# A change to a kernel

A Trainium2 kernel in Tile. Each change is traced through the code before it is run; then its result is given, and at the end why.

## The inputs

The reference program's inputs, by name, type and shape:

~~~text
L0_attn_inputs: float32 [1, 2048, 1024]
L0_attn_conv_w: float32 [3, 1024, 768]
L0_attn_conv_b: float32 [768]
L0_attn_wq: float32 [256, 16, 64]
L0_attn_bq: float32 [16, 64]
L0_attn_wk: float32 [256, 16, 64]
L0_attn_bk: float32 [16, 64]
L0_attn_wv: float32 [256, 16, 64]
L0_attn_bv: float32 [16, 64]
L0_attn_wo: float32 [16, 64, 256]
L0_attn_bo: float32 [256]
L0_attn_proj_w: float32 [256, 1024]
L0_attn_proj_b: float32 [1024]
L0_ffn_weight: float32 [1024, 1024]
L0_ffn_bias: float32 [1024]
L0_ffn_gate_w: float32 [8, 1024]
L0_ffn_in_channel_scale: float32 [8, 1024]
L0_ffn_out_channel_scale: float32 [8, 1024]
~~~

## The kernel

This version passes the check below.

~~~python
from contextlib import ExitStack
import concourse.bass as bass
import concourse.tile as tile
from concourse import mybir
from concourse.bass import ds, ts
from concourse.masks import make_identity
from concourse._compat import with_exitstack
F32 = mybir.dt.float32
F32R = mybir.dt.float32r
DRAM = bass.MemoryType.DRAM
AF = mybir.ActivationFunctionType
ALU = mybir.AluOpType
AX = mybir.AxisListType
PSUM = bass.MemoryType.PSUM
P = 128
NB = 512
EPS = 1e-5
NEG_INF = -1.0e9
@with_exitstack
def kernel_body(
    ctx: ExitStack,
    tc: tile.TileContext,
    x: bass.AP,
    conv_w: bass.AP,
    conv_b: bass.AP,
    wq: bass.AP,
    bq: bass.AP,
    wk: bass.AP,
    bk: bass.AP,
    wv: bass.AP,
    bv: bass.AP,
    wo: bass.AP,
    bo: bass.AP,
    proj_w: bass.AP,
    proj_b: bass.AP,
    weight_t: bass.AP,
    bias: bass.AP,
    gate_t: bass.AP,
    ics: bass.AP,
    ocs: bass.AP,
    out: bass.AP,
):
    nc = tc.nc
    T, D = x.shape
    E = ics.shape[0]
    W, HE = wq.shape
    DH = 64
    NT = T // P
    DC = D // P
    NW = conv_w.shape[0]
    WC = W // P
    NHP = HE // P
    NG = T // NB
    BPG = NB // P
    NH2 = D // NB
    QC = 32
    QSCALE = 1.0 / (DH**0.5)
    def pool(stack, name, bufs, **kw):
        return stack.enter_context(tc.tile_pool(name=name, bufs=bufs, reuse_waits="tile", **kw))
    const = pool(ctx, "const", 1)
    spill = pool(ctx, "spill", 1, space=DRAM)
    small = pool(ctx, "small", 4)
    banks = {n: pool(ctx, f"ps_{n}", 2, space=PSUM) for n in ("mm", "acc", "tr", "sm")}
    def bank(kind, shape, name):
        return banks[kind].tile(shape, F32, name=name, tag=kind)
    fw = pool(ctx, "fw", 1)
    tables = fw.tile([P, NB], F32R, name="tables")
    assert NH2 == 2 and 16 * E == P
    hbias = fw.tile([P, D], F32, name="hbias")
    b1 = ctx.enter_context(ExitStack())
    cwp = pool(b1, "cwp", 6)
    ve = pool(b1, "ve", 1)
    wins = b1.enter_context(ExitStack())
    xwp = pool(wins, "xwp", 2, side="right")
    ring = b1.enter_context(ExitStack())
    sw = pool(ring, "sw1", 1, side="right").tile([P, DC, D], F32R, name="sw")
    xring = pool(ring, "xring", 8, side="right")
    xnp = pool(ring, "xnp", 3, side="right")
    x1 = {}
    def load_x(t):
        x1[t] = xring.tile([P, D], F32, name=f"x1_{t}", tag="x1")
        nc.sync.dma_start(out=x1[t], in_=x[ts(t, P), :])
    def pin(ins):
        tc.keep_in_program_order(ins)
    ident = const.tile([P, P], F32, name="ident")
    make_identity(nc, ident)
    nhalf = const.tile([P, 1], F32, name="nhalf")
    nc.gpsimd.memset(nhalf, -0.5)
    gate_sb = const.tile([P, DC, QC], F32, name="gate_sb")
    nc.gpsimd.memset(gate_sb, 0.0)
    fold = const.tile([P, E], F32, name="fold")
    lower = const.tile([P, 1], F32, name="lower")
    sides = const.tile([P, 1], F32, name="sides")
    def small_constants():
        nc.vector.tensor_copy(fold, ident[:, 0:E])
        for j in range(1, 4):
            nc.vector.tensor_tensor(fold, fold, ident[:, ds(j * QC, E)], ALU.add)
        half = ident.rearrange("p (g h j) -> p g h j", g=4, h=2)[:, :, 1, :]
        nc.vector.tensor_reduce(lower, half, AX.XY, ALU.add)
        nc.vector.tensor_scalar(sides, lower, -2.0, 1.0, ALU.mult, ALU.add)
    def table_loads(tmp):
        raw = tmp[:, 0, 0:NB]
        for n, src in enumerate((ics, ocs)):
            for h in range(NH2):
                nc.gpsimd.dma_start(
                    out=raw[ts(2 * n + h, QC), :],
                    in_=src[:, ts(h, NB)].unsqueeze(0).broadcast_to([4, E, NB]),
                )
        return raw
    def lower_terms(raw):
        nc.vector.tensor_scalar(raw, raw, lower, None, ALU.mult)
    def table_terms(raw, upper):
        nc.vector.scalar_tensor_tensor(tables, upper.bitcast(F32), sides, raw, ALU.mult, ALU.add)
    conv_b_sb = const.tile([P, NW], F32, name="conv_b_sb")
    bq_sb = const.tile([P, NHP], F32, name="bq_sb")
    bk_sb = const.tile([P, NHP], F32, name="bk_sb")
    bv_sb = const.tile([P, NHP], F32, name="bv_sb")
    bo_sb = const.tile([P, WC], F32, name="bo_sb")
    def normalize(dst, src, name, pinned=False, on_vector=False):
        sums_of(dst, src, name, pinned, on_vector)()
    def sums_of(dst, src, name, pinned=False, on_vector=False):
        stats = small.tile([P, NH2, 6], F32, name=f"st_{name}", tag="stats")
        for h in range(NH2):
            ins = nc.vector.bn_stats(out=stats[:, h, :], in_=src[:, ts(h, NB)])
            if pinned:
                pin(ins)
        mv = small.tile([P, 2], F32, name=f"mv_{name}", tag="mv")
        nc.vector.bn_aggr(out=mv, in_=stats)
        rstd = small.tile([P, 1], F32, name=f"rs_{name}", tag="rstd")
        nc.vector.tensor_scalar(rstd, mv[:, 1:2], EPS, None, ALU.add)
        nc.gpsimd.tensor_tensor(rstd, rstd, nhalf, ALU.pow)
        if on_vector:
            def by_vector():
                for h in range(on_vector):
                    cols = ts(h, D // on_vector)
                    nc.vector.tensor_scalar(dst[:, cols], src[:, cols], mv[:, 0:1], rstd, ALU.subtract, ALU.mult)
            return by_vector
        shift = small.tile([P, 1], F32, name=f"sh_{name}", tag="shift")
        nc.gpsimd.tensor_scalar(shift, mv[:, 0:1], rstd, -1.0, ALU.mult, ALU.mult)
        return lambda: nc.scalar.activation(dst, src, AF.Identity, bias=shift, scale=rstd)
    class Ffn:
        def __init__(self, name, sw, work, xnp, first, end, row, ahead, after, between, beside, kept=1, leave=None):
            self.behind = False
            self.kept, self.leave = kept, leave or (lambda t, h: None)
            self.name, self.sw, self.work, self.xnp, self.first, self.end = name, sw, work, xnp, first, end
            self.row, self.ahead, self.after, self.between, self.beside = row, ahead, after, between, beside
            self.xns, self.xnTs, self.lgps, self.routs, self.rTs, self.oscs, self.ys = ({} for _ in range(7))
        def norm(self, t, pinned=False, on_vector=False):
            for n in range(t, min(t + 2, self.end)):
                self.ahead(n)
            self.norm_sums(t, pinned, on_vector)()
        def norm_sums(self, t, pinned=False, on_vector=False):
            self.xns[t] = self.xnp.tile([P, D], F32, name=f"xn_{self.name}_{t}", tag="xn")
            return sums_of(self.xns[t], self.row(t), f"{self.name}_{t}", pinned, on_vector)
        def add_bias(self, t):
            nc.gpsimd.dma_start(out=self.row(t), in_=hbias, accum_op=ALU.add)
        def transpose(self, t, copies=(nc.scalar.copy, nc.scalar.copy)):
            xn = self.xns.pop(t)
            xnT = self.work.tile([P, DC, P], F32, name=f"xnT_{self.name}_{t}", tag="xnT", bufs=3)
            for h, copy in enumerate(copies):
                tr = bank("tr", [P, 4, P], f"tr_{self.name}_{t}_{h}")
                for c in range(4):
                    nc.tensor.transpose(tr[:, c, :], xn[:, ts(4 * h + c, P)], ident)
                copy(xnT[:, 4 * h : 4 * h + 4, :], tr)
            self.xnTs[t] = xnT
        def gate(self, t):
            xnT = self.xnTs[t]
            lgp = bank("sm", [P, P], f"lgp_{self.name}_{t}")
            for c in range(DC):
                nc.tensor.matmul(
                    lgp[ts(c % 4, QC), :],
                    lhsT=gate_sb[:, c, :],
                    rhs=xnT[:, c, :],
                    start=(c < 4),
                    stop=(c >= DC - 4),
                )
            lgs = small.tile([P, P], F32, name=f"lgs_{self.name}_{t}", tag="lgs", bufs=2)
            nc.scalar.copy(lgs, lgp)
            self.lgps[t] = lgs
        def route(self, t, beside=lambda: None):
            lg = bank("sm", [P, E], f"lg_{self.name}_{t}")
            nc.tensor.matmul(lg, lhsT=self.lgps.pop(t), rhs=fold, start=True, stop=True)
            nmax = small.tile([P, 1], F32, name=f"nm_{self.name}_{t}", tag="nmax")
            nc.vector.tensor_reduce(nmax, lg, AX.X, ALU.max, negate=True)
            rout = small.tile([P, E], F32, name=f"ro_{self.name}_{t}", tag="rout")
            rsum = small.tile([P, 1], F32, name=f"rsum_{self.name}_{t}", tag="rsum")
            nc.scalar.activation(rout, lg, AF.Exp, bias=nmax, accum_out=rsum)
            beside()
            nc.vector.reciprocal(rsum, rsum)
            rhl = small.tile([P, 8, 2, E], F32R, name=f"rhl_{self.name}_{t}", tag="rhl")
            copies = rout.unsqueeze(1).broadcast_to([P, 8, E])
            nc.vector.tensor_scalar(rhl[:, :, 0, :], copies, rsum, None, ALU.mult)
            nc.vector.scalar_tensor_tensor(
                rhl[:, :, 1, :], copies, rsum, rhl[:, :, 0, :].bitcast(F32), ALU.mult, ALU.subtract
            )
            self.routs[t] = rhl
        def turn(self, t):
            rt = bank("sm", [P, P], f"rt_{self.name}_{t}")
            nc.tensor.transpose(rt, self.routs.pop(t).bitcast(F32).rearrange("p a b e -> p (a b e)"), ident)
            rT = small.tile([P, P], F32R, name=f"rT_{self.name}_{t}", tag="rT", bufs=2)
            nc.vector.tensor_copy(rT, rt)
            self.rTs[t] = rT
        def scale(self, t, copy=nc.scalar.copy, out=False, lows=(nc.gpsimd, nc.gpsimd)):
            xnT, rT = self.xnTs.pop(t), self.rTs[t]
            yhl = self.work.tile([P, 2, DC, P], F32R, name=f"y_{self.name}_{t}", tag="y")
            scs = [bank("tr", [P, 4, P], f"is_{self.name}_{t}_{h}") for h in range(NH2)]
            for c in range(4):
                for h, sc in enumerate(scs):
                    nc.tensor.matmul(
                        sc[:, c, :],
                        lhsT=tables[ts(h, QC), ts(c, P)],
                        rhs=rT[ts(h, QC), :],
                        start=True,
                        stop=True,
                    )
            if out:
                self.out_scale(t)
            for h, sc in enumerate(scs):
                y = xnT[:, 4 * h : 4 * h + 4, :]
                nc.vector.tensor_tensor(y, y, sc, ALU.mult)
                yh, yl = (yhl[:, n, 4 * h : 4 * h + 4, :] for n in range(2))
                copy(yh, y)
                lows[h].tensor_tensor(yl, y, yh.bitcast(F32), ALU.subtract)
            self.ys[t] = yhl
        def out_scale(self, t):
            rT = self.rTs.pop(t)
            osc = self.work.tile([P, D], F32, name=f"os_{self.name}_{t}", tag="osc")
            pos = [bank("acc", [P, NB], f"po_{self.name}_{t}_{h}") for h in range(NH2)]
            for h, po in enumerate(pos):
                rows = ts(NH2 + h, QC)
                nc.tensor.matmul(po, lhsT=rT[rows, :], rhs=tables[rows, :], start=True, stop=True)
            for h, po in enumerate(pos):
                nc.scalar.mul(osc[:, ts(h, NB)], po, 0.5)
            self.oscs[t] = osc
        def main(self, t, *halves, beside={}, apart=DC):
            y, xrow = self.ys[t], self.row(t)
            pms = {h: bank("mm", [P, NB], f"pm_{self.name}_{t}_{h}") for h in halves}
            for c, h in [(c, h) for c in range(apart) for h in halves] + [
                (c, h) for h in halves for c in range(apart, DC)
            ]:
                if h == halves[0] and c in beside:
                    beside[c]()
                for n in range(2):
                    ins = nc.tensor.matmul(
                        pms[h],
                        lhsT=y[:, n, c, :],
                        rhs=self.sw[:, c, ts(h, NB)],
                        start=(c == 0 and n == 0),
                        stop=(c == DC - 1 and n == 1),
                    )
                    if self.behind:
                        pin(ins)
                        self.behind = False
                if c == DC - 1:
                    o, xt = self.oscs[t][:, ts(h, NB)], xrow[:, ts(h, NB)]
                    nc.vector.tensor_tensor(pms[h], pms[h], o, ALU.mult)
                    nc.vector.tensor_tensor(xt, xt, pms[h], ALU.add)
                    self.leave(t, h)
            if NH2 - 1 in pms:
                del self.ys[t], self.oscs[t]
        def fill(self):
            a = self.first
            return [
                lambda: [(self.norm(t, t > a), self.add_bias(t)) for t in range(a, a + 3)],
                lambda: self.on(self.transpose, a),
                lambda: self.on(self.gate, a),
                lambda: (self.on(self.route, a), self.on(self.transpose, a + 1)),
                lambda: (self.on(self.turn, a), self.on(self.gate, a + 1)),
                lambda: self.scale(a, out=True),
                lambda: (self.on(self.route, a + 1), self.on(self.transpose, a + 2)),
                lambda: (self.on(self.turn, a + 1), self.norm(a + 3, True), self.add_bias(a + 3)),
            ]
        def on(self, stage, t, *more):
            if self.first <= t < self.end:
                stage(t, *more)
        def run(self, first):
            self.behind = first > self.first
            for t in range(first, self.end):
                if t + 2 not in self.lgps:
                    self.on(self.gate, t + 2)
                if t + 1 < self.end:
                    self.scale(t + 1, out=True)
                self.main(t, 0, beside={DC // 2: lambda: self.on(self.route, t + 2)})
                self.on(self.transpose, t + 3)
                self.on(self.between, t - 2)
                self.on(self.norm, t + 4, t < self.kept)
                self.on(self.add_bias, t + 4)
                self.main(t, 1, beside={DC // 2: lambda: self.on(self.turn, t + 2)})
                self.on(self.after, t - 1)
                self.beside(t)
    NK = 8
    SCALES = (1.0, -2.0 / 9, -2.0 / 9, 1.0 / 90, 1.0 / 90, 1.0 / 180, 1.0 / 180, 1.0)
    PAIRS = ((1, 2), (3, 4), (5, 6))
    QT = 3 * P // 6
    NQ = -(-T // 6)
    TRIPLES = -(-NT // 3)
    SIZES = [min(QT, NQ - n * QT) for n in range(TRIPLES)]
    ROW = QT + 1
    LEFT, RIGHT = 5 * ROW - 1, QT
    AT = (LEFT, *(j * ROW for j in range(6)), 1)
    KEPT = (TRIPLES - 2, TRIPLES - 1)
    win_dram = [spill.tile([P, DC, 6 * ROW], F32, name=f"win_{n}") for n in range(KEPT[0])]
    x2, x2ns, xws = {}, {}, {}
    V = {k: ve.tile([P, DC, NQ], F32, name=f"v_{k}", tag=f"v{k}") for k in (0, NK - 1)}
    def next_x(t):
        if t not in x1:
            load_x(t)
    def window(n):
        if n not in xws:
            xws[n] = xwp.tile([P, DC, 6 * ROW], F32, name=f"xw_{n}", tag="xw")
            if SIZES[n] < QT:
                rows6 = xws[n].rearrange("p c (k q) -> p c k q", q=ROW)
                nc.gpsimd.memset(rows6[:, :, :, SIZES[n] - 1 :], 0.0)
            else:
                nc.gpsimd.memset(xws[n][:, :, 2 * ROW - 1 :: ROW], 0.0)
            if n == 0:
                nc.gpsimd.memset(xws[n][:, :, LEFT : LEFT + 1], 0.0)
        return xws[n]
    def norm_x2(t):
        x2_sums(t)()
    def x2_sums(t):
        xn = x2ns[t] = xnp.tile([P, D], F32, name=f"x2n_{t}", tag="xn")
        x2[t] = spill.tile([P, D], F32, name=f"x2_{t}")
        nc.sync.dma_start(out=x2[t], in_=x1[t])
        return sums_of(xn, x1.pop(t), f"x2_{t}", on_vector=2 * (t + 1 == NT))
    def transpose_x2(t):
        xn = x2ns.pop(t)
        n, third = divmod(t, 3)
        xw = window(n)
        at = third * P
        head = -at % 6
        tail = (at + P) % 6
        for h in range(DC // 4):
            tr = bank("acc", [P, 4, P], f"tr2_{t}_{h}")
            for c in range(4):
                nc.tensor.transpose(tr[:, c, :], xn[:, ts(4 * h + c, P)], ident)
            rows6 = xw[:, 4 * h : 4 * h + 4, :].rearrange("p c (k q) -> p c k q", q=ROW)
            q, whole = (at + head) // 6, (P - head - tail) // 6
            copy = nc.scalar.copy
            copy(
                rows6[:, :, :, ds(q, whole)],
                tr[:, :, head : P - tail].rearrange("p c (q k) -> p c k q", k=6),
            )
            if head:
                copy(rows6[:, :, 6 - head : 6, q - 1], tr[:, :, 0:head])
            if tail:
                copy(rows6[:, :, 0:tail, q + whole], tr[:, :, P - tail : P])
        if third == 2 or t + 1 == NT:
            end_transform(n, 0)
        if third == 0 and n > 0:
            nc.gpsimd.tensor_copy(xws[n - 1][:, :, RIGHT : RIGHT + 1], xw[:, :, 0:1])
            if n - 1 not in KEPT:
                store_window(n - 1)
        if t == NT - 3:
            window(TRIPLES - 1)
        if third == 2 and n + 1 < TRIPLES:
            nc.gpsimd.tensor_copy(window(n + 1)[:, :, LEFT : LEFT + 1], xw[:, :, LEFT + QT : LEFT + ROW])
    def tokens(xw, n):
        return [xw[:, :, ds(at, SIZES[n])] for at in AT]
    def columns(k, n):
        return V[k][:, :, ds(n * QT, SIZES[n])]
    def end_transform(n, k, pinned=False):
        d = tokens(xws[n], n)
        a, b, c, e = (d[0], d[2], d[4], d[6]) if k == 0 else (d[7], d[5], d[3], d[1])
        v = columns(k, n)
        kept = pin if pinned else lambda ins: None
        kept(nc.vector.tensor_tensor(v, c, b, ALU.subtract))
        kept(nc.vector.scalar_tensor_tensor(v, v, 5.25, a, ALU.mult, ALU.add))
        kept(nc.vector.tensor_tensor(v, v, e, ALU.subtract))
    def store_window(n):
        end_transform(n, NK - 1)
        nc.sync.dma_start(out=win_dram[n], in_=xws[n])
    def load_window(n, pl):
        xws[n] = pl.tile([P, DC, 6 * ROW], F32, name=f"xl_{n}", tag="xw")
        nc.scalar.dma_start(out=xws[n], in_=win_dram[n])
    VT = 3
    def transform(n, k, tf, into=columns):
        _, d1, d2, d3, d4, d5, d6, _ = tokens(xws[n], n)
        a, b = into(k, n), into(k + 1, n)
        tmp = tf.tile([P, DC, QT], F32, name=f"vt_{n}_{k}", tag="vt", bufs=VT)[:, :, 0 : SIZES[n]]
        f, even, odd, last = {
            1: (-4.25, 1.0, 1.0, 1.0),
            3: (-5.0, 0.25, 4.0, 0.5),
            5: (-1.25, 4.0, 0.25, 2.0),
        }[k]
        nc.vector.scalar_tensor_tensor(a, d4, f, d2, ALU.mult, ALU.add)
        nc.vector.scalar_tensor_tensor(a, a, even, d6, ALU.mult, ALU.add)
        nc.vector.scalar_tensor_tensor(tmp, d3, f, d1, ALU.mult, ALU.add)
        nc.vector.scalar_tensor_tensor(tmp, d5, odd, tmp, ALU.mult, ALU.add)
        nc.vector.scalar_tensor_tensor(b, tmp, -last, a, ALU.mult, ALU.add)
        nc.vector.scalar_tensor_tensor(a, tmp, last, a, ALU.mult, ALU.add)
    WORDER = [*range(2 * WC, NW), *range(2 * WC)]
    def beside(t):
        if t >= NT - 3:
            for i in (2 * (t - NT + 3), 2 * (t - NT + 3) + 1):
                load_g(WORDER[i], 0, pinned=True)
    gs, us, ms = {}, {}, {}
    def load_g(w, *taps, pinned=False):
        for j in taps:
            gs[w, j] = cwp.tile([P, DC, P], F32, name=f"g_{w}_{j}", tag="cw")
            ins = nc.sync.dma_start(out=gs[w, j], in_=conv_w[w, :, j])
            if pinned:
                pin(ins)
    qkv_dram = [spill.tile([P, T], F32, name=f"qkv_{w}") for w in range(NW)]
    def taps_begin(w, ks, up):
        b = up.tile([P, DC, P], F32, name=f"u_{w}_{ks[1]}", tag=f"u{ks[1]}")
        us.setdefault(w, {})[ks[1]] = b
        if ks[0] == 1:
            pin(nc.gpsimd.dma_start(out=b, in_=conv_w[w, :, 0]))
            nc.gpsimd.dma_start(out=b, in_=conv_w[w, :, 2], accum_op=ALU.add)
        else:
            four, one = (2, 0) if ks[0] == 3 else (0, 2)
            nc.scalar.mul(b, gs[w, four], 4.0)
            nc.gpsimd.dma_start(out=b, in_=conv_w[w, :, one], accum_op=ALU.add)
    def taps_end(w, ks, up):
        a = us[w][ks[0]] = up.tile([P, DC, P], F32, name=f"u_{w}_{ks[0]}", tag=f"u{ks[0]}")
        b = us[w][ks[1]]
        f = 1.0 if ks[0] == 1 else 2.0
        pin(nc.vector.scalar_tensor_tensor(a, gs[w, 1], f, b, ALU.mult, ALU.add))
        pin(nc.vector.scalar_tensor_tensor(b, gs[w, 1], -f, b, ALU.mult, ALU.add))
    turns = iter(range(NW * NK))
    accs = {}
    FIRST = 4 * QT
    def product_columns(w, k, uk, lo, hi):
        if (w, k) not in accs:
            accs[w, k] = bank(("mm", "acc")[next(turns) // 2 % 2], [P, NQ], f"cv_{w}_{k}")
        for c in range(DC):
            nc.tensor.matmul(
                accs[w, k][:, lo:hi],
                lhsT=uk[:, c, :],
                rhs=V[k][:, c, lo:hi],
                start=(c == 0),
                stop=(c == DC - 1),
            )
    def product(w, k, uk, mp):
        product_columns(w, k, uk, FIRST if (w, k) in accs else 0, NQ)
        acc = accs.pop((w, k))
        m = ms.setdefault(w, {})
        m[k] = mp.tile([P, NQ], F32, name=f"m_{w}_{k}", tag=f"m{k}", bufs=NW if k in (0, NK - 1) else 1)
        if k == 1:
            nc.scalar.activation(m[k], acc, AF.Identity, bias=conv_b_sb[:, w : w + 1], scale=SCALES[k])
        else:
            nc.scalar.mul(m[k], acc, SCALES[k])
    def conv_ends(mp, tf, up, xs):
        at0 = KEPT[0] * QT
        y6 = mp.tile([P, NQ, 6], F32, name="kept", tag="y6", bufs=1).rearrange("p q j -> p (q j)")
        kept = y6[:, 0 : 2 * DC * (NQ - at0)].rearrange("p (k c q) -> p k c q", k=2, c=DC)
        def aside(k, n):
            return kept[:, k - 5, :, ds(n * QT - at0, SIZES[n])]
        jobs = [
            *((n, k) for n in KEPT for k in (1, 3, 5)),
            *((n, k) for n in range(KEPT[0]) for k in (1, 3)),
        ]
        loads = {(KEPT[0], 5): (1, xwp), (KEPT[1], 5): (2, xwp), (0, 3): (3, xs)}
        load_window(0, xs)
        begun = WORDER[0]
        taps_begin(begun, PAIRS[2], up)
        for at in range(2 * NW):
            last, i = divmod(at, NW)
            w = WORDER[i]
            product(w, last * (NK - 1), gs[w, 2 * last], mp)
            if at == 0:
                for n in KEPT:
                    end_transform(n, NK - 1, True)
            if not last:
                load_g(w, 2)
                if w == begun:
                    taps_begin(w, PAIRS[0], up)
                    taps_begin(w, PAIRS[1], up)
            elif i == 0:
                load_g(w, 1)
            elif i < 4:
                load_g(WORDER[1], (1, 2, 0)[i - 1])
            share = len(jobs) * at // (2 * NW), len(jobs) * (at + 1) // (2 * NW)
            for n, k in jobs[slice(*share)]:
                transform(n, k, tf, aside if k == 5 else columns)
                if (n, k) in loads:
                    load_window(*loads[n, k])
        return kept
    def last_transforms(tf, kept):
        for k in PAIRS[-1]:
            V[k] = ve.tile([P, DC, NQ], F32, name=f"v_{k}", tag=f"v{0 if k == 5 else NK - 1}")
            nc.scalar.copy(V[k][:, :, KEPT[0] * QT :], kept[:, k - 5])
        for n in (1, 2, 3, 0):
            transform(n, 5, tf)
            if n == 1:
                load_window(0, xwp)
    def outputs(w, mp):
        m = ms[w]
        y = mp.tile([P, NQ, 6], F32, name=f"y6_{w}", tag="y6", bufs=1)
        s1, s2, s3 = (mp.tile([P, NQ], F32, name=f"c_{w}_{n}", tag=f"c{n}", bufs=1) for n in range(3))
        d1, d2, d3 = m[2], m[4], m[6]
        add, stt = nc.vector.tensor_tensor, nc.vector.scalar_tensor_tensor
        def both(s, d, k):
            add(s, m[k], m[k + 1], ALU.add)
            add(d, m[k], m[k + 1], ALU.subtract)
        both(s1, d1, 1)
        both(s2, d2, 3)
        add(m[0], m[0], s1, ALU.add)
        add(m[0], m[0], s2, ALU.add)
        add(m[7], m[7], d1, ALU.add)
        stt(m[7], d2, 32.0, m[7], ALU.mult, ALU.add)
        r1, r3 = m[1], m[3]
        stt(r1, d2, 2.0, d1, ALU.mult, ALU.add)
        stt(r3, s2, 4.0, s1, ALU.mult, ALU.add)
        stt(d1, d2, 8.0, d1, ALU.mult, ALU.add)
        stt(s1, s2, 16.0, s1, ALU.mult, ALU.add)
        both(s3, d3, 5)
        for j, (c, f, r) in enumerate(
            ((s3, 32.0, m[0]), (d3, 16.0, r1), (s3, 8.0, r3), (d3, 4.0, d1), (s3, 2.0, s1), (d3, 1.0, m[7]))
        ):
            stt(y[:, :, j], c, f, r, ALU.mult, ALU.add)
        nc.sync.dma_start(out=qkv_dram[w], in_=y.rearrange("p q j -> p (q j)")[:, 0:T])
    def begin(ffn, work):
        raws = {}
        def load_raw(c):
            pl, tag = (cwp, "cw") if c < 6 else (xring, "x1")
            raws[c] = pl.tile([P, D], F32, name=f"raw_{c}", tag=tag)
            nc.sync.dma_start(out=raws[c], in_=weight_t[ts(c, P), :])
        def sign(*chunks):
            for c in chunks:
                nc.scalar.activation(sw[:, c, :], raws[c], AF.Sign)
        tmp = work.tile([P, 2, D], F32, name="tables_raw", tag="y")
        upper = work.tile([P, 2, D], F32R, name="tables_upper", tag="y")[:, 0, 0:NB]
        rows = work.tile([P, D], F32, name="gate_rows", tag="osc")[0:DC, :]
        nc.scalar.dma_start(out=rows, in_=gate_t.rearrange("(c p) e -> c (p e)", p=P))
        load_x(0)
        load_x(1)
        for c in range(DC):
            load_raw(c)
            if c == 5:
                nc.sync.dma_start(out=hbias, in_=bias.broadcast_to([P, D]))
        load_x(2)
        load_x(3)
        load_x(4)
        load_x(5)
        raw = table_loads(tmp)
        small_constants()
        gt = bank("sm", [P, E, DC], "gt")
        for e in range(E):
            nc.tensor.transpose(gt[:, e, :], rows.rearrange("c (p e) -> c e p", e=E)[:, e, :], ident[0:DC, 0:DC])
        nc.scalar.copy(gate_sb[:, :, 0:E], gt.rearrange("p e c -> p c e"))
        on_vector = (nc.vector.tensor_copy,) * 2
        ffn.norm_sums(0, on_vector=2)()
        norm = ffn.norm_sums(1, on_vector=1)
        ffn.transpose(0)
        norm()
        sign(0)
        ffn.gate(0)
        ffn.route(0, lambda: (nc.scalar.copy(upper, raw), lower_terms(raw)))
        ffn.transpose(1)
        table_terms(raw, upper)
        ffn.turn(0)
        sign(1)
        ffn.scale(0, lows=(nc.vector, nc.gpsimd))
        ffn.gate(1)
        sign(2)
        nc.scalar.mul(hbias, hbias, 0.5)
        ffn.add_bias(0)
        norms = {}
        def part(*steps):
            def run():
                for stage, *a in steps:
                    stage(*a)
            return run
        def sums(t, on_vector=False):
            norms[t] = ffn.norm_sums(t, on_vector=on_vector)
        def apply(t):
            norms.pop(t)()
        beside = {
            1: part((sign, 3)),
            2: part((sums, 2, 1), (ffn.route, 1), (sign, 4)),
            3: part((sign, 5), (apply, 2)),
            4: part((ffn.turn, 1), (sign, 6, 7), (ffn.transpose, 2, on_vector)),
            5: part((ffn.scale, 1), (ffn.add_bias, 1), (sums, 3, 1)),
            6: part((ffn.out_scale, 0), (ffn.gate, 2)),
        }
        ffn.main(0, 0, 1, beside=beside, apart=DC - 2)
        apply(3)
        ffn.out_scale(1)
        ffn.add_bias(2)
        rest = []
        ffn.main(1, 0, beside={
            2: part((ffn.route, 2), (sums, 4)),
            4: part((ffn.transpose, 3), (apply, 4), (ffn.add_bias, 4)),
            6: part((ffn.turn, 2)),
        })
        ffn.gate(3)
        ffn.scale(2, out=True)
        ffn.add_bias(3)
        ffn.main(1, 1, beside={
            1: lambda: rest.append(x2_sums(0)),
            3: part((ffn.route, 3), (ffn.transpose, 4)),
            5: part((sums, 5)),
            6: part((ffn.turn, 3)),
        })
        ffn.gate(4)
        rest[0]()
        apply(5)
        ffn.add_bias(5)
    with ExitStack() as ph:
        work = pool(ph, "work1", 2, side="right")
        ffn = Ffn("f1", sw, work, xnp, 0, NT, lambda t: x1[t], next_x, norm_x2, transpose_x2, beside)
        with tc.manual_schedule():
            begin(ffn, work)
        for dst, src in ((conv_b_sb, conv_b), (bq_sb, bq), (bk_sb, bk), (bv_sb, bv), (bo_sb, bo)):
            tc.keep_in_program_order(nc.sync.dma_start(out=dst, in_=src))
        ffn.run(2)
    norm_x2(NT - 1)
    transpose_x2(NT - 2)
    product_columns(WORDER[0], 0, gs[WORDER[0], 0], 0, FIRST)
    transpose_x2(NT - 1)
    product_columns(WORDER[1], 0, gs[WORDER[1], 0], 0, FIRST)
    ring.close()
    up = pool(b1, "up", 1)
    vm = pool(b1, "vm", 1)
    mp = pool(b1, "mp", 1)
    for k in range(1, 5):
        V[k] = vm.tile([P, DC, NQ], F32, name=f"v_{k}", tag=f"v{k}")
    xs = pool(wins, "xs", 1, side="right")
    tf = pool(wins, "tf", 1, side="right")
    kept = conv_ends(mp, tf, up, xs)
    for ks in PAIRS[:2]:
        taps_end(WORDER[0], ks, up)
    b2 = ctx.enter_context(ExitStack())
    qkvs = {}
    def load_qkv(g, pl):
        qkvs[g] = [pl.tile([P, WC, NB], F32, name=f"qkv_{g}_{n}", tag=f"qkv{n}") for n in range(3)]
        for w in WORDER:
            n, c = divmod(w, WC)
            nc.sync.dma_start(out=qkvs[g][n][:, c, :], in_=qkv_dram[w][:, ts(g, NB)])
    def load_rows(pl, w_dram, name, n):
        w_sb = pl.tile([P, w_dram.shape[0] // P, n], F32, name=name)
        pin(nc.sync.dma_start(out=w_sb, in_=w_dram.rearrange("(c p) n -> p c n", p=P)))
        return w_sb
    for i, w in enumerate(WORDER):
        for ks in PAIRS:
            for k in ks:
                product(w, k, us[w][k], mp)
            if i == 0 and ks[0] == 1:
                last_transforms(tf, kept)
                wins.close()
                taps_end(w, PAIRS[-1], up)
            if ks[0] == 1 and i + 2 < NW:
                load_g(WORDER[i + 2], 1, 2, 0)
            if i + 1 < NW:
                taps_begin(WORDER[i + 1], ks, up)
            if ks is PAIRS[-1]:
                outputs(w, mp)
            if i + 1 < NW:
                taps_end(WORDER[i + 1], ks, up)
        if i == 1:
            aw = pool(b2, "aw", 1, side="right")
            qkv0 = pool(b2, "qkv0", 1, side="right")
            wv_sb, wq_sb, wk_sb = (load_rows(aw, a, n, HE) for a, n in ((wv, "wv_sb"), (wq, "wq_sb"), (wk, "wk_sb")))
    load_qkv(0, qkv0)
    b1.close()
    b3 = ctx.enter_context(ExitStack())
    sw2 = pool(b3, "sw2", 1).tile([P, DC, D], F32R, name="sw2")
    f2 = ctx.enter_context(ExitStack())
    rring = pool(b3, "rring", 8)
    rows, x3 = {}, {}
    def load_rows2(t):
        if t in rows:
            return
        rows[t] = rring.tile([P, D], F32, name=f"xf_{t}", tag="x")
        nc.sync.dma_start(out=rows[t], in_=x3[t])
    def store(t):
        nc.sync.dma_start(out=out[ts(t, P), :], in_=rows.pop(t))
    def leave(t, h):
        if t + 1 == NT:
            nc.sync.dma_start(out=out[ts(t, P), ts(h, NB)], in_=rows[t][:, ts(h, NB)])
    with ExitStack() as ph:
        ow = pool(ph, "ow", 1)
        ap2 = pool(ph, "ap2", 2)
        ap4 = pool(ph, "ap4", 4)
        qkv1 = pool(b2, "qkv1", 1, side="right")
        load_qkv(1, qkv1)
        wo_sb, pw_sb = load_rows(ow, wo, "wo_sb", W), load_rows(ow, proj_w, "pw_sb", D)
        projb_sb = ow.tile([P, D], F32, name="projb_sb")
        pin(nc.sync.dma_start(out=projb_sb, in_=proj_b.broadcast_to([P, D])))
        PPV = NB // P
        steps = [(g, hp) for g in range(NG) for hp in range(NHP)]
        vhs, qks, prs, pTs, oTs, accs = {}, {}, {}, {}, {}, {}
        def stage_qkv(g, hp):
            if hp == 0 and g > 0 and g + 1 < NG:
                load_qkv(g + 1, (qkv0, qkv1)[(g + 1) % 2])
            if g == 2:
                raw = rring.tile([P, D], F32, name=f"raw2_{hp}", tag="x")
                nc.sync.dma_start(out=raw, in_=weight_t[ts(hp, P), :])
                nc.scalar.activation(sw2[:, hp, :], raw, AF.Sign)
            if hp == 1:
                for t in range(g * BPG, (g + 1) * BPG):
                    rows[t] = rring.tile([P, D], F32, name=f"xr_{t}", tag="x")
                    pin(nc.sync.dma_start(out=rows[t], in_=x2[t]))
            if 3 <= hp < 3 + BPG:
                xt = rows[g * BPG + hp - 3]
                pin(nc.gpsimd.tensor_tensor(xt, xt, projb_sb, ALU.add))
            for half in (0, 1) if (g, hp) == (0, 0) else (hp // PPV,) if hp % PPV == 0 and (g, hp) != (0, PPV) else ():
                vh = ap2.tile([P, BPG, NB], F32, name=f"vh_{g}_{half}", tag="vh")
                for b in range(BPG):
                    pv = bank("mm", [P, NB], f"pv_{g}_{half}_{b}")
                    for c in range(WC):
                        nc.tensor.matmul(
                            pv,
                            lhsT=qkvs[g][2][:, c, ts(b, P)],
                            rhs=wv_sb[:, c, ts(half, NB)],
                            start=(c == 0),
                            stop=(c == WC - 1),
                        )
                    if b % 2 == 0 or g == 0:
                        nc.scalar.copy(vh[:, b, :], pv)
                    else:
                        nc.vector.tensor_copy(vh[:, b, :], pv)
                vhs[g, half] = vh
            got = []
            for n, w_sb in enumerate((wq_sb, wk_sb)):
                pq = bank("mm", [P, NB], f"pq_{g}_{hp}_{n}")
                for c in range(WC):
                    nc.tensor.matmul(
                        pq,
                        lhsT=w_sb[:, c, ts(hp, P)],
                        rhs=qkvs[g][n][:, c, :],
                        start=(c == 0),
                        stop=(c == WC - 1),
                    )
                h = ap2.tile([P, NB], F32, name=f"qk_{g}_{hp}_{n}", tag=f"qk{n}")
                if n == 0:
                    nc.vector.tensor_scalar(h, pq, bq_sb[:, hp : hp + 1], QSCALE, ALU.add, ALU.mult)
                else:
                    nc.vector.tensor_scalar(h, pq, bk_sb[:, hp : hp + 1], None, ALU.add)
                got.append(h)
            qks[g, hp] = got
        def stage_softmax(g, hp):
            qh, kh = qks.pop((g, hp))
            sc = [bank("tr", [P, BPG, P], f"sc_{g}_{hp}_{j}") for j in range(2)]
            for b in range(BPG):
                for j in range(2):
                    nc.tensor.matmul(
                        sc[j][:, b, :],
                        lhsT=qh[ts(j, DH), ts(b, P)],
                        rhs=kh[ts(j, DH), ts(b, P)],
                        start=True,
                        stop=True,
                    )
            prs[g, hp] = []
            for j in range(2):
                p = ap4.tile([P, BPG, P], F32, name=f"p_{g}_{hp}_{j}", tag="p")
                nc.scalar.copy(p, sc[j])
                nc.gpsimd.affine_select(
                    out=p,
                    in_=p,
                    pattern=[[0, BPG], [-1, P]],
                    compare_op=ALU.is_ge,
                    fill=NEG_INF,
                    base=0,
                    channel_multiplier=1,
                )
                nmax = small.tile([P, BPG], F32, name=f"anm_{g}_{hp}_{j}", tag="anmax")
                nc.vector.tensor_reduce(nmax, p, AX.X, ALU.max, negate=True)
                asum = small.tile([P, BPG], F32, name=f"asum_{g}_{hp}_{j}", tag="asum")
                for b in range(BPG):
                    nc.scalar.activation(
                        p[:, b, :],
                        p[:, b, :],
                        AF.Exp,
                        bias=nmax[:, b : b + 1],
                        accum_out=asum[:, b : b + 1],
                    )
                nc.vector.reciprocal(asum, asum)
                nc.vector.tensor_tensor(p, p, asum.unsqueeze(2).broadcast_to([P, BPG, P]), ALU.mult)
                prs[g, hp].append(p)
        def stage_transpose(g, hp):
            pTs[g, hp] = []
            for j, p in enumerate(prs.pop((g, hp))):
                pt = bank("sm", [P, BPG, P], f"pt_{g}_{hp}_{j}")
                for b in range(BPG):
                    nc.tensor.transpose(pt[:, b, :], p[:, b, :], ident)
                pT = ap4.tile([P, BPG, P], F32, name=f"pT_{g}_{hp}_{j}", tag="pT")
                if j == 0:
                    nc.scalar.copy(pT, pt)
                else:
                    nc.vector.tensor_copy(pT, pt)
                pTs[g, hp].append(pT)
        def stage_values(g, hp):
            pT, vh = pTs.pop((g, hp)), vhs[g, hp // PPV]
            po = bank("sm", [P, BPG, P], f"ao_{g}_{hp}")
            for b in range(BPG):
                for j in range(2):
                    nc.tensor.matmul(
                        po[ts(j, DH), b, :],
                        lhsT=vh[:, b, ds((hp % PPV) * P + j * DH, DH)],
                        rhs=pT[j][:, b, :],
                        start=True,
                        stop=True,
                    )
            oT = ap2.tile([P, BPG, P], F32, name=f"oT_{g}_{hp}", tag="oT")
            nc.vector.tensor_scalar(oT, po, bv_sb[:, hp : hp + 1], None, ALU.add)
            oTs[g, hp] = oT
        def stage_wo(g, hp):
            oT = oTs.pop((g, hp)).rearrange("p b q -> p (b q)")
            if hp == 0:
                accs[g] = [bank("acc", [P, NB], f"acc_{g}_{m}") for m in range(WC)]
            for m in range(WC):
                nc.tensor.matmul(
                    accs[g][m],
                    lhsT=wo_sb[:, hp, ts(m, P)],
                    rhs=oT,
                    start=(hp == 0),
                    stop=(hp == NHP - 1),
                )
            if hp == NHP - 1:
                o2T = ap2.tile([P, WC, NB], F32, name=f"o2T_{g}", tag="o2T", bufs=1)
                for m in range(WC):
                    nc.scalar.activation(o2T[:, m, :], accs[g][m], AF.Identity, bias=bo_sb[:, m : m + 1])
                accs[g] = o2T
        def stage_proj(g):
            o2T = accs.pop(g)
            for b in range(BPG):
                for h in range(NH2):
                    pp = bank("mm", [P, NB], f"pp_{g}_{b}_{h}")
                    for m in range(WC):
                        nc.tensor.matmul(
                            pp,
                            lhsT=o2T[:, m, ts(b, P)],
                            rhs=pw_sb[:, m, ts(h, NB)],
                            start=(m == 0),
                            stop=(m == WC - 1),
                        )
                    xt = rows[g * BPG + b][:, ts(h, NB)]
                    nc.vector.tensor_tensor(xt, pp, xt, ALU.add)
                t = g * BPG + b
                x3[t] = spill.tile([P, D], F32, name=f"x3_{t}")
                nc.sync.dma_start(out=x3[t], in_=rows.pop(t))
        stages = (stage_qkv, stage_softmax, stage_transpose, stage_values, stage_wo)
        ended, parts = None, []
        for i in range(len(steps) + len(stages)):
            for n, stage in enumerate(stages):
                if 0 <= i - n < len(steps):
                    stage(*steps[i - n])
                if n == 0 and i == len(steps) - 1:
                    b2.close()
                    work = pool(f2, "work2", 2, side="right")
                    ffn = Ffn("f2", sw2, work, pool(f2, "xn2", 3, side="right"), 0, NT, lambda t: rows[t], load_rows2, store, lambda t: None, lambda t: None, NT, leave)
                    parts = ffn.fill()
                if n == 1 and ended is not None:
                    stage_proj(ended)
                    ended = None
                if n in (1, 3) and i >= len(steps) and parts:
                    parts.pop(0)()
            last = i - (len(stages) - 1)
            if 0 <= last < len(steps) and steps[last][1] == NHP - 1:
                ended = steps[last][0]
    for part in parts:
        part()
    ffn.run(0)
    f2.close()
    b3.close()
def kernel(**inputs):
    import numpy as _np
    import concourse.bacc as _bacc
    import concourse.tile as _tile
    from concourse import mybir as _mybir
    from concourse.bass_utils import run_bass_kernel_spmd as _run
    i = {
        n.replace("L0_attn_", "").replace("L0_ffn_", ""): _np.asarray(v) for n, v in inputs.items()
    }
    def columns(b):
        return b.reshape(-1, P).T
    d, w3 = i["conv_w"].shape[1:]
    w = i["wq"].shape[0]
    laid = {
        "x": i["inputs"].reshape(-1, d),
        "conv_w": i["conv_w"].reshape(3, d // P, P, w3 // P, P).transpose(3, 2, 0, 1, 4),
        "conv_b": columns(i["conv_b"]),
        "wq": i["wq"].reshape(w, -1),
        "bq": columns(i["bq"]),
        "wk": i["wk"].reshape(w, -1),
        "bk": columns(i["bk"]),
        "wv": i["wv"].reshape(w, -1),
        "bv": columns(i["bv"]),
        "wo": i["wo"].reshape(-1, w),
        "bo": columns(i["bo"]),
        "proj_w": i["proj_w"],
        "proj_b": i["proj_b"].reshape(1, d),
        "weight_t": i["weight"].T,
        "bias": i["bias"].reshape(1, d),
        "gate_t": i["gate_w"].T,
        "ics": i["in_channel_scale"],
        "ocs": i["out_channel_scale"],
    }
    nc = _bacc.Bacc("TRN2", target_bir_lowering=False, num_devices=1)
    arrays, args = {}, []
    for name, a in laid.items():
        a = _np.ascontiguousarray(a)
        arrays[f"in_{name}_dram"] = a
        args.append(
            nc.dram_tensor(f"in_{name}_dram", a.shape, _mybir.dt.from_np(a.dtype), kind="ExternalInput").ap()
        )
    args.append(nc.dram_tensor("out_0_dram", laid["x"].shape, _mybir.dt.float32, kind="ExternalOutput").ap())
    with _tile.TileContext(nc) as tc:
        kernel_body(tc, *args)
    r = _run(nc, [arrays], core_ids=[0])
    return r.results[0]["out_0_dram"].reshape(i["inputs"].shape)
~~~

## The check

Each version is built for the chip and then run in the instruction-level simulator with its race detector on. The run must end, and the outputs must be finite and agree with the reference within bounds. A version can fail by a data race, a semaphore race, a deadlock, NaN or inf, wrong values, a read of memory that it has not written, or a refusal by the build. The simulator fills memory that was never written with NaN and refuses most reads of bytes that still belong to an earlier tile. Tile gives a tile its slot at its first write; tiles of one tag take their slots in the order in which the code first writes them, while other ready work may be reordered; a deadlock over slots is found when the kernel is built.

## Change 1, to the kernel above

~~~diff
--- before.py
+++ after.py
@@ -98,19 +98,21 @@
         half = ident.rearrange("p (g h j) -> p g h j", g=4, h=2)[:, :, 1, :]
         nc.vector.tensor_reduce(lower, half, AX.XY, ALU.add)
         nc.vector.tensor_scalar(sides, lower, -2.0, 1.0, ALU.mult, ALU.add)
-    def table_loads(tmp):
-        raw = tmp[:, 0, 0:NB]
+    def table_loads(raw):
         for n, src in enumerate((ics, ocs)):
             for h in range(NH2):
                 nc.gpsimd.dma_start(
                     out=raw[ts(2 * n + h, QC), :],
                     in_=src[:, ts(h, NB)].unsqueeze(0).broadcast_to([4, E, NB]),
                 )
-        return raw
-    def lower_terms(raw):
-        nc.vector.tensor_scalar(raw, raw, lower, None, ALU.mult)
-    def table_terms(raw, upper):
-        nc.vector.scalar_tensor_tensor(tables, upper.bitcast(F32), sides, raw, ALU.mult, ALU.add)
+    def upper_terms(raw, upper, n):
+        nc.scalar.copy(upper[ts(n, P // 2), :], raw[ts(n, P // 2), :])
+    def table_terms(raw, upper, n):
+        at = ts(n, P // 2)
+        nc.vector.tensor_scalar(raw[at, :], raw[at, :], lower[at, :], None, ALU.mult)
+        nc.vector.scalar_tensor_tensor(
+            tables[at, :], upper[at, :].bitcast(F32), sides[at, :], raw[at, :], ALU.mult, ALU.add
+        )
     conv_b_sb = const.tile([P, NW], F32, name="conv_b_sb")
     bq_sb = const.tile([P, NHP], F32, name="bq_sb")
     bk_sb = const.tile([P, NHP], F32, name="bk_sb")
@@ -520,9 +522,9 @@
         def sign(*chunks):
             for c in chunks:
                 nc.scalar.activation(sw[:, c, :], raws[c], AF.Sign)
-        tmp = work.tile([P, 2, D], F32, name="tables_raw", tag="y")
-        upper = work.tile([P, 2, D], F32R, name="tables_upper", tag="y")[:, 0, 0:NB]
         rows = work.tile([P, D], F32, name="gate_rows", tag="osc")[0:DC, :]
+        tmp = work.tile([P, D], F32, name="tables_raw", tag="osc")
+        raw, upper = tmp[:, 0:NB], tmp[:, NB:D].bitcast(F32R)
         nc.scalar.dma_start(out=rows, in_=gate_t.rearrange("(c p) e -> c (p e)", p=P))
         load_x(0)
         load_x(1)
@@ -534,7 +536,7 @@
         load_x(3)
         load_x(4)
         load_x(5)
-        raw = table_loads(tmp)
+        table_loads(raw)
         small_constants()
         gt = bank("sm", [P, E, DC], "gt")
         for e in range(E):
@@ -545,14 +547,17 @@
         norm = ffn.norm_sums(1, on_vector=1)
         ffn.transpose(0)
         norm()
+        upper_terms(raw, upper, 0)
+        table_terms(raw, upper, 0)
         sign(0)
         ffn.gate(0)
-        ffn.route(0, lambda: (nc.scalar.copy(upper, raw), lower_terms(raw)))
+        ffn.route(0)
         ffn.transpose(1)
-        table_terms(raw, upper)
         ffn.turn(0)
         sign(1)
         ffn.scale(0, lows=(nc.vector, nc.gpsimd))
+        upper_terms(raw, upper, 1)
+        table_terms(raw, upper, 1)
         ffn.gate(1)
         sign(2)
         nc.scalar.mul(hbias, hbias, 0.5)
~~~

### Trace

1. Hunks in order.
   - `table_loads` takes `raw` and no longer slices or returns it. `lower_terms` is gone. `upper_terms(raw, upper, n)` and `table_terms(raw, upper, n)` work on partitions `ts(n, P // 2)`, so 0-63 and 64-127, and touch `raw`, `upper`, `lower`, `sides`, `tables`.
   - In `begin`, the two `tag="y"` tiles go. One `[P, D]` tile `tables_raw` with `tag="osc"` follows `gate_rows`. `raw` is columns 0-511 and `upper` is columns 512-1023 bitcast to F32R.
   - The call becomes `table_loads(raw)`.
   - Half 0 of the table work is placed after `norm()`, before `sign(0)`. `ffn.route(0)` loses its callback. Half 1 is placed after `ffn.scale(0, ...)`.

2. Shapes. D = 1024 since `NH2 == 2`, and E = 8 since `16 * E == P`. `raw` is [128, 512] and `upper` is [128, 512], disjoint columns of a 4096-byte row. The other `osc` tiles are also `[P, D]` F32, so the slot size is unchanged; `y` keeps its 8192-byte size through `yhl`. No space grows.

3. Who writes `raw`? The four DMAs use rows `ts(2 * n + h, QC)`: (0,0) gives 0-31, (0,1) gives 32-63, (1,0) gives 64-95, (1,1) gives 96-127. Each source `[4, 8, 512]` fills 32 rows by 512 columns. All of `raw` is covered before the first `nc.scalar.copy(upper[...], raw[...])`, and Tile makes that copy wait for the overlapping DMAs.

4. Are `upper` bytes written before being read? Half 0 copies partitions 0-63 and `table_terms(.., 0)` reads exactly those. Half 1 does the same for 64-127. The writer output is F32R, so the rounding that the split needs still happens; the read is through `bitcast(F32)`. Both views are 4 bytes per element, so the bitcast keeps 512 columns and an aligned start at byte 2048.

5. Arithmetic. `lower` is the row sum of `ident` over the second 16 of each 32 columns, so it is 1 on partitions 16-31 of each quadrant and 0 elsewhere; `sides` is -1 or 1. Row 5: raw becomes 0, and tables = upper * 1 + 0, the rounded value. Row 20: tables = -upper + raw, the remainder. Row 70, in half 1: 70 mod 32 = 6, giving upper. Row 127: the remainder. Could the in-place multiply spoil raw before the copy reads it? For each n, `upper_terms` precedes `table_terms`, and the overlap of the ScalarE read with the VectorE write is a dependency Tile tracks. Half 0's multiply touches partitions 0-63 only, so half 1's later copy sees unmultiplied data.

6. Does anyone read `tables` too early? `scale(0)` takes `tables[ts(h, QC), ts(c, P)]` with h = 0, 1: partitions 0-63, columns up to 511. Those were written by half 0, earlier in the text. `out_scale` uses `rows = ts(NH2 + h, QC)`: partitions 64-95 and 96-127. The first `out_scale(0)` is in `main(0, ...)` at beside key 6, after `upper_terms(raw, upper, 1)` and `table_terms(raw, upper, 1)`. The call `ffn.scale(0, lows=...)` leaves `out` False, so it does not reach `out_scale` prematurely. The partition split fits the two consumers exactly.

7. Operand rules. For half 1, `tensor_scalar` has raw, lower and output all starting at partition 64. `scalar_tensor_tensor` has two SBUF inputs, both starting at 64, with `sides` also at 64 and `tables` at 64. The VectorE hang described by the Trainium skill in "VectorE: DVE Perf Modes" needs two inputs starting in different quadrants; here they share one. Half 0 starts everywhere at 0. Scalars are [64, 1] F32. The ScalarE copy is SBUF to SBUF between disjoint columns. Nothing is in PSUM.

8. Same-engine chaining. VectorE writes `raw[at]` and immediately reads it in the next instruction. That page warns that the drain does not make this safe without a semaphore. Both accesses name the same tile bytes, so Tile generates the wait. `lower` and `sides` come from `small_constants()`, earlier on VectorE, with tracked reads.

9. Slots of `osc`, bufs = 2. First writes in text order: `gate_rows` by the scalar DMA, `tables_raw` by the GpSimd DMA, `os_f1_0` by `nc.scalar.mul` in `out_scale(0)`, then `os_f1_1` in `out_scale(1)`. `gate_rows` takes slot 0 and is last read by the `gt` transposes, long before `out_scale(0)`. `tables_raw` takes slot 1 and is last read by `table_terms(.., 1)`, before `main(0, ...)`. `os_f1_1` can take slot 1 after that. Could `os_f1_0` be waiting on a tile whose last use is later? No: both earlier tiles are finished in the text. `os_f1_2` comes in `scale(2, out=True)`, after `main(0, 0, 1)` consumed `os_f1_0`.

10. Slots of `y`. `y_f1_0` and `y_f1_1` now find both slots fresh. `scale(1)` at beside key 5 writes `y_f1_1` while `y_f1_0` is in use; two slots suffice. `y_f1_2` in `scale(2)` comes after `main(0, 0, 1)` ends. The removed tiles only took away waits on these slots.

11. Engine order under `tc.manual_schedule()`. Is a cycle possible now that the half 0 copy sits ahead of `sign(0)` and the `lgs` copy on ScalarE? The copy waits only for GpSimd-issued DMAs, whose destination slot has no earlier owner. On GpSimd they precede the `pow` work and wait for nothing downstream. VectorE half 0 waits for that copy and for the same DMAs. Half 1's ScalarE copy follows the `yh` copies of `scale(0)`; VectorE half 1 follows its multiplies and the h = 0 subtraction, which need just those copies and PE products. PE reaches `out_scale(0)` later. Every edge points backward in the text.

12. `ffn.route(0)` uses the default `beside=lambda: None`, so the call is well formed. No remaining caller of `lower_terms` or of the two-argument `table_terms` is printed. `raw` and `upper` are local names and clash with nothing; the loop lists use `raws`.

13. Access to `tables`: PE reads partitions 0-63 for `scale(0)`, and VectorE half 1 writes 64-127. These bytes are disjoint, so neither order matters. Any conservative dependency also points from earlier to later and closes no cycle.

14. Weighing: coverage, order, slots and quadrants all close. The riskiest new access is `out_scale(0)` reading `tables` 64-127 after the delayed half; it closes by `table_terms(raw, upper, 1)` standing before `ffn.main(0, 0, 1, ...)`. A small residue remains for the F32R view onto an F32 tile. The forecast is a pass.

Verdict before the run: it passes the check (chance of passing: 90 in 100).

### Result

The version passed the check.

## Why change 1 passed

A near version deadlocked:

~~~text
DeadlockException: Deadlock detected!
Tile xw_2_1444 (needed by I-1445, InstMemset from kernel.py::319) is waiting for a slot of tag 'xw' of pool 'xwp' (bufs=2); all of that tag's slots are held by xw_0_687, xw_1_999.
Tile y_f1_0_264 (needed by I-276, InstTensorCopy from kernel.py::226) is waiting for a slot of tag 'y' of pool 'work1' (bufs=2); all of that tag's slots are held by tables_raw_133, tables_upper_134.
Tile x1_6_704 (needed by I-705, InstDMACopy from kernel.py::82) is waiting for a slot of tag 'x1' of pool 'xring' (bufs=8); all of that tag's slots are held by raw_6_154, raw_7_156, x1_0_137, x1_1_139, x1_2_158, x1_3_160, x1_4_162, x1_5_164.
[cut]
~~~

From that version to this one:

~~~diff
--- before.py
+++ after.py
@@ -99,6 +99,5 @@
         nc.vector.tensor_reduce(lower, half, AX.XY, ALU.add)
         nc.vector.tensor_scalar(sides, lower, -2.0, 1.0, ALU.mult, ALU.add)
-    def table_loads(tmp):
-        raw = tmp[:, 0, 0:NB]
+    def table_loads(raw):
         for n, src in enumerate((ics, ocs)):
             for h in range(NH2):
@@ -107,5 +106,4 @@
                     in_=src[:, ts(h, NB)].unsqueeze(0).broadcast_to([4, E, NB]),
                 )
-        return raw
     def upper_terms(raw, upper, n):
         nc.scalar.copy(upper[ts(n, P // 2), :], raw[ts(n, P // 2), :])
@@ -525,7 +523,7 @@
             for c in chunks:
                 nc.scalar.activation(sw[:, c, :], raws[c], AF.Sign)
-        tmp = work.tile([P, 2, D], F32, name="tables_raw", tag="y")
-        upper = work.tile([P, 2, D], F32R, name="tables_upper", tag="y")[:, 0, 0:NB]
         rows = work.tile([P, D], F32, name="gate_rows", tag="osc")[0:DC, :]
+        tmp = work.tile([P, D], F32, name="tables_raw", tag="osc")
+        raw, upper = tmp[:, 0:NB], tmp[:, NB:D].bitcast(F32R)
         nc.scalar.dma_start(out=rows, in_=gate_t.rearrange("(c p) e -> c (p e)", p=P))
         load_x(0)
@@ -539,5 +537,5 @@
         load_x(4)
         load_x(5)
-        raw = table_loads(tmp)
+        table_loads(raw)
         small_constants()
         gt = bank("sm", [P, E, DC], "gt")
~~~

The change delays half 1 of the tables: `upper_terms(raw, upper, 1)` and `table_terms(raw, upper, 1)` stand after `ffn.scale(0, ...)`, inside `tc.manual_schedule()`. `raw` and `upper` therefore stay alive across the first write of `y_f1_0`, the `copy(yh, y)` in `scale(0)`. That is where it could most easily have broken.

The line that keeps it right is `tmp = work.tile([P, D], F32, name="tables_raw", tag="osc")`, with `raw` and `upper` cut from its two column halves. Tag `y` then has both slots free for `y_f1_0` and `y_f1_1`. In tag `osc`, `gate_rows` and `tables_raw` fill the two slots, and the next first write, `os_f1_0`, comes from `out_scale(0)` in `ffn.main(0, 0, 1, ...)`, after the last read of either tile.

The near version kept both tiles in tag `y`. Its message says `y_f1_0_264`, needed by I-276, waits while `tables_raw_133` and `tables_upper_134` hold both slots. Their last users come later in the fixed order, so neither slot can be freed. The waits for `x1_6` and `xw_2` are likely consequences further down.

The deciding rule comes from the check's text and the message: a tile takes its slot at its first write, and the wait must not depend on work ordered behind it.

On a chip. No chip run of this version is shown, and a pass in the simulator leaves that open.

The trace in hindsight. The forecast was right. Steps 9 to 11 decided it: step 9 shows that both `osc` slots are done with before `out_scale(0)`, step 10 that both `y` slots are fresh for `scale(0)`, and step 11 that the waits point backward in the fixed order. The final weighing picked the read of `tables` 64-127 by `out_scale(0)` as riskiest; the near run shows that the tag of `raw` and `upper` was the sharper risk, which step 10 had closed. The pass settles, for the build and simulator, the doubt left in step 14 about the F32R view of an F32 tile.

To carry over. When a change under a manual schedule moves the last use of a scratch tile past another stage, list every first write of the same tag between the old and new place, and check that a slot is free by then without work ordered later.
